# Multi-head cross-attention with input norm and output projection

A Trainium2 kernel in raw Bass, and a series of changes to it. Each change is traced through the code, then its result is given.

The kernel unrolls one list of 14 work items per batch over 8 batches, and every engine walks the same step numbers with fixed lags. PE writes scores to PSUM, DVE takes the negated row maximum, ACT applies the exponential, and DVE turns the probabilities in 32-wide blocks into `blocks`. DMAs carry those blocks into regions of `turned_p`, where ACT rounds a high part, Pool subtracts it to leave a low part, and PE multiplies with the context. One PSUM bank, `ps_m`, is shared by the uses listed in `USES`, numbered by `use_no`. Counting semaphores such as `block_turned`, `landed`, `product`, `bank_made` and `bank_read` order the engines.

## The inputs

The reference program's inputs, by name, type and shape:

~~~text
x: float32 [8, 100, 128]
ctx_1024: float32 [8, 1444, 128]
L0_xattn_wq: float32 [128, 1024]
L0_xattn_wk: float32 [128, 1024]
L0_xattn_wv: float32 [128, 1024]
L0_xattn_wo: float32 [1024, 128]
L0_xattn_norm_w: float32 [128]
~~~

## The kernel

This version passes the check below. Parts that the changes do not touch are left out, as marked.

~~~python
from contextlib import ExitStack
import concourse.bass as bass
from concourse import mybir
F32 = mybir.dt.float32
F32R = mybir.dt.float32r
ALU = mybir.AluOpType
ACT = mybir.ActivationFunctionType
AX = mybir.AxisListType
EPS = 1e-6
DH = 64
P = 128
QD = 32
def bass_two_cross_attentions(nc, x, ctx_in, wq, wk, wv, wo, norm_w, out):
    B, Q, D = x.shape
    S = ctx_in.shape[1]
    H = wq.shape[1] // DH
    HP = H // 2
    R = H * Q
    FULL = S // P
    TAIL = S - FULL * P
    TW = TAIL + 1
    MAIN = FULL * P
    SLOTS = FULL + 1
    RUN = SLOTS * QD
    assert D == P and 3 * TW <= P and R % 2 == 0 and B % 2 == 0 and R == 12 * P + 64 and Q > 96
    LATE = -1
    ITEMS = [0, 1, 2, 3, 4, 5, 6, 7, 8, 9, LATE, 12, 10, 11]
    STEPS = len(ITEMS)
    NG = STEPS // 2
    ODD = ITEMS.index(LATE) // 2
    CHUNKS = [(0, 512), (512, 512), (1024, S - 1024)]
    NC = len(CHUNKS)
    TURN_SLOTS = [(0, 4), (4, 4), (8, 3)]
    DMA_LAG, HI_LAG, LO_LAG, PV_LAG = 3, 5, 5, 7
    STASHED = [1, 3, 6]
    TOTAL = STEPS * B + 2 * ODD + PV_LAG + 2
    LAST_LATE = STEPS * B + ITEMS.index(LATE)
    def item_at(step):
        b, s = divmod(step, STEPS)
        if step < 0 or b > B:
            return None
        item = ITEMS[s]
        return item if (1 <= b if item == LATE else b < B) else None
    def rows(item):
        return Q if item == LATE else min(P, R - P * item)
    def quadrants(item):
        return 2 if rows(item) <= 2 * QD else 4
    UPTO = []
    for step in range(STEPS * (B + 1)):
        UPTO.append((UPTO[-1] if UPTO else 0) + (item_at(step) is not None))
    def upto(step):
        return 0 if step < 0 else UPTO[min(step, len(UPTO) - 1)]
    GROUPS = [(b, g) for b in range(B + 1) for g in range(NG)
              if item_at(STEPS * b + 2 * g) is not None or item_at(STEPS * b + 2 * g + 1) is not None]
    def group_at(step, lag):
        b, s = divmod(step - lag, STEPS)
        return ((b, s // 2) if (b, s // 2) in GROUPS else None), s % 2
    def number(group):
        return GROUPS.index(group)
    def tiles(group, piece):
        b, g = group
        there = [t for t in range(2) if item_at(STEPS * b + 2 * g + t) is not None
                 and quadrants(item_at(STEPS * b + 2 * g + t)) > 2 * piece]
        return (there[0], len(there)) if there else None
    PIECES = [(group, piece) for group in GROUPS for piece in range(2) if tiles(group, piece)]
    def pieces_to(group, piece=1):
        return len([k for k in PIECES if k <= (group, piece)])
    def moves(group, piece):
        if group[1] in STASHED:
            return 4 * piece
        return 8 if tiles(group, piece) else 0
    def landed_value(group, piece):
        same = [k for k in GROUPS if number(k) % 2 == number(group) % 2 and k <= group]
        return 16 * sum(moves(k, piece) for k in same)
    def stashes(group):
        return len([k for k in GROUPS if k[1] in STASHED and k <= group])
    UNITS = []
    for b, g in GROUPS:
        if g != ODD:
            UNITS.append(("pair", b, g))
        else:
            if b >= 1:
                UNITS.append(("late", b - 1, g))
            if b < B:
                UNITS.append(("last", b, g))
    def unit_no(unit):
        return UNITS.index(unit) + 1
    def last_unit_no(group):
        b, g = group
        if g != ODD:
            return unit_no(("pair", b, g))
        return unit_no(("last", b, g)) if b < B else unit_no(("late", b - 1, g))
    def product_at(step):
        group, half = group_at(step, PV_LAG)
        if group is None:
            return None
        b, g = group
        if g != ODD:
            return ("pair", b, g), half, 2
        unit = ("late", b - 1, g) if half == 0 else ("last", b, g)
        return (unit, 0, 1) if unit in UNITS else None
    def finished_at(step):
        had = product_at(step - 1)
        return had[0] if had is not None and had[1] == had[2] - 1 else None
    OUT_HEADS = {(4, "B"): range(0, 4), (5, "B"): range(4, 8), (6, "B"): range(8, 12), (7, "A"): range(12, 16)}
    OUT_STEP = 7
    ROW_STEP = 8
    FIN_STEP = 4
    CTX_STEPS = [11, 12, 13]
    ODD_PAIRS = {(2, "A"): 0, (3, "A"): 1, (8, "B"): 2, (9, "A"): 3, (10, "A"): 4, (10, "B"): 5}
    EVEN_PAIRS = {(0, "A"): 6, (1, "A"): 7}
    SPLIT_STEPS = [4, 5]
    SPLIT_SLOTS = [(0, 6), (6, 11)]
    LO_STEPS = [5, 6]
    CTX0_LO_STEPS = [1, 2]
    STACK_STEP = 4
    LOAD_STEP = 7
    STORE_STEP = 5
    def bank_uses(step, place):
        b, s = divmod(step, STEPS)
        if b == 0:
            if place == "A" and s < HP - 1:
                yield "pair", 0, s + 1
        elif b % 2 == 1:
            if (s, place) in ODD_PAIRS and b + 1 < B:
                yield "pair", b + 1, ODD_PAIRS[s, place]
        elif (s, place) in EVEN_PAIRS and b < B:
            yield "pair", b, EVEN_PAIRS[s, place]
        if (s, place) == (FIN_STEP, "A") and b >= 2:
            yield "final", b - 2, 0
        if (s, place) == (OUT_STEP, "A") and 1 <= b <= B:
            yield "out", b - 1, 0
        if (s, place) == (ROW_STEP, "A") and 1 <= b <= B:
            yield "rows", b - 1, 0
        if s in CTX_STEPS and place == "A" and b + 1 < B:
            yield "ctx", b + 1, CTX_STEPS.index(s)
    USES = [use for step in range(TOTAL) for place in "AB" for use in bank_uses(step, place)]
    def use_no(use):
        return USES.index(use) + 1
    HI_USES = [use for use in USES if use[0] in ("pair", "ctx")]
    def hi_no(use):
        return HI_USES.index(use) + 1
    def head_cols(h):
        at = (h % 2) * HP + h // 2
        return slice(P * at, P * (at + 1))
    stash = nc.dram_tensor("stashed_blocks", [2, P, 4, 2 * RUN], F32).ap()
    with ExitStack() as stack:
        def sb(name, shape, dt=F32):
            return stack.enter_context(nc.sbuf_tensor(name, shape, dt))
        def sem(name):
            return stack.enter_context(nc.semaphore(name))
        ident = sb("ident", [P, P])
        lo_rows = sb("lo_rows", [P, 1])
        hi_rows = sb("hi_rows", [P, 1])
        norm_col = sb("norm_col", [P, 1])
        x_T = sb("x_T", [P, B * Q])
        xn_T = sb("xn_T", [P, B * Q])
        wqk = sb("wqk", [P, H * D])
        wvo = sb("wvo", [P, H * D])
        q_hi = sb("q_hi", [P, 2, R], F32R)
        q_lo = sb("q_lo", [P, 2, R], F32R)
# ... lines 162 to 168 left out
        tails = [sb(f"tails{i}", [P, P]) for i in range(2)]
        neg_max = sb("neg_max", [P, STEPS])
        sums = sb("sums", [P, STEPS])
        late_rinv = sb("late_rinv", [P, 1])
        ones_rows = sb("ones_rows", [P, D])
# ... lines 174 to 181 left out
        result = sb("result", [P, D])
        blocks = sb("blocks", [P, 2, 4, 2, SLOTS, QD])
        with ExitStack() as early:
            def staged(name, shape):
                return early.enter_context(nc.sbuf_tensor(name, shape, F32))
# ... lines 187 to 199 left out
        LO_REGIONS = [0, 1, 3]
        HI_REGIONS = [2, 4]
        def lo_region(group):
            return LO_REGIONS[number(group) % 3]
        def hi_region(group):
            return HI_REGIONS[number(group) % 2]
        def ps(name, banks):
            return stack.enter_context(nc.psum_tensor(name, [P, banks, 512], F32))
# ... lines 208 to 210 left out
        WQK_BANKS = [(0, ps_s[:, 0]), (2, ps_s[:, 2]), (1, ps_o[:, 0]), (3, ps_s[:, 4])]
        PAIR0_BANK = ps_s[:, 0]
        CTX0_BANKS = [ps_s[:, 4], ps_s[:, 5], ps_s[:, 3]]
        WEIGHT_BANKS = [ps_s[:, 4], ps_s[:, 5]]
        WVT_STEPS = {1: 0, 2: 1}
        WVO_STEPS = {3: 0, 4: 1, 5: 2, 6: 3}
# ... lines 217 to 241 left out
        wvT_copied = sem("wvT_copied")
        wvo_made = sem("wvo_made")
        wvo_ready = sem("wvo_ready")
        ctx0_turned = sem("ctx0_turned")
        ctx0_hi = sem("ctx0_hi")
        ctx0_lo = sem("ctx0_lo")
        pair0_made = sem("pair0_made")
        pair0_hi = sem("pair0_hi")
        pair0_lo = sem("pair0_lo")
        scored = sem("scored")
        maxed = sem("maxed")
        exped = sem("exped")
        tail_hi = sem("tail_hi")
        tail_split = sem("tail_split")
        block_turned = sem("block_turned")
        stashed = sem("stashed")
        landed = [[sem(f"landed{piece}_{i}") for i in range(2)] for piece in range(2)]
        rounded = sem("rounded")
        remainder = sem("remainder")
        product = sem("product")
        product_part = sem("product_part")
        product_out = sem("product_out")
        narrow_raw = sem("narrow_raw")
        ones_begun = sem("ones_begun")
        ones_ready = sem("ones_ready")
        inverted = sem("inverted")
        late_inverted = sem("late_inverted")
        bank_made = sem("bank_made")
        bank_hi = sem("bank_hi")
        bank_read = sem("bank_read")
        c_hi_done = sem("c_hi_done")
# ... lines 273 to 279 left out
        def need(eng, semaphore, value):
            if value > 0:
                eng.wait_ge(semaphore, value)
        def of_pair(q, j):
            return q[:, :, 2 * Q * j:2 * Q * (j + 1)].rearrange("p a (h q) -> p h a q", h=2)
        def in_bank(bank):
            return bank[:, 0:4 * Q].rearrange("p (h a q) -> p h a q", h=2, a=2)
        def cT_main(cT, c):
            j0, nj = TURN_SLOTS[c]
            return cT[:, 0:MAIN].rearrange("p (b j i) -> p j b i", b=4, i=QD)[:, j0:j0 + nj]
        def ps_main(bank, c):
            return bank[:, 0:P * TURN_SLOTS[c][1]].rearrange("p (j b i) -> p j b i", b=4, i=QD)
        def cT_tail(cT):
            return cT[:, MAIN:S]
        def ps_tail(bank):
            return bank[:, P * TURN_SLOTS[NC - 1][1]:P * TURN_SLOTS[NC - 1][1] + TAIL]
        def score_tile(step, m):
            at = NC * (step % 2)
            return ps_s[0:m, at:at + NC, :].rearrange("p b n -> p (b n)")[:, 0:S]
        def move(group, a, k):
            t0, nt = tiles(group, a // 2)
            src = blocks[QD * a:QD * (a + 1), number(group) % 2, k, t0:t0 + nt, :, :]
            dst = turned_p[QD * k:QD * (k + 1), lo_region(group), 2 * a + t0:2 * a + t0 + nt, :, :]
            return dst.rearrange("p t s j -> p (t s j)").bitcast(F32), src.rearrange("p t s j -> p (t s j)")
        def of_piece(region, group, piece, n):
            t0, nt = tiles(group, piece)
            return turned_p[:, region].rearrange("p (a t) s j -> p a t (s j)", t=2)[
                :, 2 * piece:2 * piece + 2, t0:t0 + nt, 0:n]
        block = stack.enter_context(nc.Block())
        @block.sync
        def _(sp):
            def load_ctx(b):
                main = ctx_in[b:b + 1, 0:MAIN, :].rearrange("a (p j) d -> p (a j) d", j=FULL)
                sp.dma_start(ctx_raw[:, 0:FULL, :], main).then_inc(ctx_loaded, 16)
                for k in range(3):
                    sp.dma_start(ctx_raw[k * TW:k * TW + TAIL, FULL, :], ctx_in[b, MAIN:S, :])\
                        .then_inc(ctx_loaded, 16)
            sp.dma_start(x_rows[0:Q, :, :], x.rearrange("b q d -> q b d")).then_inc(x_loaded, 16)
            for i in range(2):
                half = slice(512 * i, 512 * (i + 1))
                sp.dma_start(wq_sb[:, half], wq[:, half]).then_inc(wq_loaded[i], 16)
                sp.dma_start(wk_sb[:, half], wk[:, half]).then_inc(wk_loaded[i], 16)
                if i == 0:
                    sp.dma_start(norm_col[:, :], norm_w.rearrange("(d a) -> d a", a=1)).then_inc(norm_loaded, 16)
                    sp.wait_ge(consts_begun, 1)
                    load_ctx(0)
            sp.dma_start(wv_sb[:, :], wv).then_inc(wvo_loaded, 16)
            sp.dma_start(wo_sb[:, :, :], wo.rearrange("(g e) d -> e g d", e=P)).then_inc(wvo_loaded, 16)
            def spread(group):
                b, g = group
                n = number(group)
                sp.wait_ge(block_turned, 2 * upto(STEPS * b + 2 * g + 1))
                if n >= 3:
                    sp.wait_ge(product, last_unit_no(GROUPS[n - 3]))
                elif n == 2:
                    sp.wait_ge(wvo_ready, 4)
                elif n == 0:
                    sp.wait_ge(wqk_ready, 4)
                    sp.wait_ge(xT_copied, 2)
                if g in STASHED:
                    put_away(group)
                    return
                for a in range(4):
                    for k in range(4):
                        if tiles(group, a // 2) is not None:
                            sp.dma_start(*move(group, a, k)).then_inc(landed[a // 2][n % 2], 16)
            def put_away(group):
                at = stashes(group)
                if at > 2:
                    had = [k for k in GROUPS if k[1] in STASHED][at - 3]
                    sp.wait_ge(landed[1][number(had) % 2], landed_value(had, 1))
                sp.dma_start(stash[at % 2].rearrange("p k n -> p (k n)"),
                             blocks[:, number(group) % 2, :, :, :, :].rearrange("p k t s j -> p (k t s j)"))\
                    .then_inc(stashed, 16)
            def bring_back(group):
                at = stashes(group)
                sp.wait_ge(stashed, 16 * at)
                for k in range(4):
                    src = stash[at % 2, :, k, :].rearrange("(a i) n -> i a n", a=4)
                    dst = turned_p[QD * k:QD * (k + 1), lo_region(group), :, :, :]
                    sp.dma_start(dst.rearrange("p (a t) s j -> p a (t s j)", t=2).bitcast(F32), src)\
                        .then_inc(landed[1][number(group) % 2], 16)
            for step in range(TOTAL):
                b, s = divmod(step, STEPS)
                group, half = group_at(step, DMA_LAG)
                if group is not None and half == 0:
                    spread(group)
                elif group is not None and group[1] in STASHED:
                    bring_back(group)
                if s == LOAD_STEP and b + 1 < B:
                    if b:
                        sp.wait_ge(bank_made, use_no(("ctx", b, NC - 1)))
                    else:
                        sp.wait_ge(ctx0_turned, NC)
                    sp.wait_ge(c_lo_done, 2 * (b + 1))
                    sp.wait_ge(stack_steps, 3 * (b + 1))
                    load_ctx(b + 1)
                if s == STORE_STEP and b >= 2:
                    sp.wait_ge(bank_read, use_no(("final", b - 2, 0)))
                    sp.dma_start(out[b - 2, :, :], result[0:Q, :]).then_inc(stored, 16)
            sp.wait_ge(bank_read, use_no(("final", B - 1, 0)))
            sp.dma_start(out[B - 1, :, :], result[0:Q, :]).then_inc(stored, 16)
            sp.wait_ge(stored, 16 * B)
        @block.gpsimd
        def _(pool):
# ... lines 385 to 411 left out
            def stack_tail(b):
                raw = ctx_raw[:, FULL, :]
                dst = c_hi[b % 2][:, FULL, :]
                pool.tensor_copy(tail_a[:, :].bitcast(F32R), raw).then_inc(stack_steps, 1)
                pool.wait_ge(stack_steps, 3 * b + 1)
                pool.tensor_tensor(dst, raw, tail_a[:, :], ALU.subtract).then_inc(stack_steps, 1)
                pool.wait_ge(stack_steps, 3 * b + 2)
                pool.tensor_scalar(tail_a[:, :], tail_a[:, :], hi_rows[:, 0:1], None, ALU.mult)\
                    .then_inc(tail_masked, 1)
                pool.tensor_scalar(dst, dst.bitcast(F32), lo_rows[:, 0:1], None, ALU.mult)\
# ... lines 422 to 427 left out
            def split_tail(step):
# ... lines 429 to 435 left out
                for c in range(2):
                    pool.tensor_copy(t[0:m, c * TW:(c + 1) * TW].bitcast(F32R), src).then_inc(tail_hi, 1)
                pool.wait_ge(tail_hi, 2 * k)
                pool.tensor_tensor(t[0:m, 2 * TW:3 * TW].bitcast(F32R), src, t[0:m, 0:TW],
                                   ALU.subtract).then_inc(tail_split, 1)
            def take_remainder(group, piece):
                if group is None or tiles(group, piece) is None:
                    return
                lo = of_piece(lo_region(group), group, piece, FULL * QD)
                hi = of_piece(hi_region(group), group, piece, FULL * QD)
                pool.wait_ge(rounded, pieces_to(group, piece))
                pool.tensor_tensor(lo, lo.bitcast(F32), hi.bitcast(F32), ALU.subtract).then_inc(remainder, 1)
            def ctx_lo(b, part):
                j0, j1 = SPLIT_SLOTS[part]
                pool.wait_ge(c_hi_done, 2 * b + part + 1)
                pool.tensor_tensor(c_lo[b % 2][:, j0:j1, :], ctx_raw[:, j0:j1, :],
                                   c_hi[b % 2][:, j0:j1, :].bitcast(F32), ALU.subtract).then_inc(c_lo_done, 1)
            for step in range(TOTAL):
# ... lines 454 to 460 left out
                if s == STACK_STEP and 1 <= b < B:
                    if b >= 2:
                        pool.wait_ge(product, unit_no(("late", b - 2, ODD)))
                    pool.wait_ge(ctx_loaded, 64 * (b + 1))
                    stack_tail(b)
# ... lines 466 to 472 left out
        def _(act):
            def copy_wqT(half):
                act.wait_ge(wT_turned, 2 * half + 1)
                act.activation(wqT[:, 512 * half:512 * (half + 1)], WEIGHT_BANKS[0], ACT.Copy).then_inc(wqT_copied, 1)
            def copy_wkT(half):
                act.wait_ge(wT_turned, 2 * half + 2)
                act.activation(wkT[:, 512 * half:512 * (half + 1)], WEIGHT_BANKS[1], ACT.Copy).then_inc(wkT_copied, 1)
            def copy_wqk(k):
                i, bank = WQK_BANKS[k]
                act.wait_ge(wqk_made, k + 1)
                act.activation(wqk[:, 512 * i:512 * (i + 1)], bank, ACT.Copy,
                               scale=norm_col[:, 0:1]).then_inc(wqk_ready, 1)
# ... lines 485 to 510 left out
            def round_bank(step, place):
                b, s = divmod(step, STEPS)
                for use in bank_uses(step, place):
                    what, bb, k = use
                    if what == "pair":
                        act.wait_ge(bank_made, use_no(use))
                        act.activation(of_pair(q_hi, k), in_bank(ps_m[:, 0]), ACT.Copy).then_inc(bank_hi, 1)
                    elif what == "ctx":
                        act.wait_ge(bank_made, use_no(use))
                        t = act.activation(cT_main(cT_hi[bb % 2], k), ps_main(ps_m[:, 0], k), ACT.Copy)
                        if k == NC - 1:
                            t = act.activation(cT_tail(cT_hi[bb % 2]), ps_tail(ps_m[:, 0]), ACT.Copy)
                        t.then_inc(bank_hi, 1)
            def exponential(step):
                item = item_at(step)
                if item is None:
                    return
                m, s = rows(item), step % STEPS
                act.wait_ge(maxed, upto(step))
                need(act, block_turned, 2 * upto(step - 2))
                act.activation(probs[step % 2][0:m, 0:S], score_tile(step, m), ACT.Exp,
                               bias=neg_max[0:m, s:s + 1],
                               accum_out=sums[0:m, s:s + 1]).then_inc(exped, 1)
            def round_piece(group, piece):
                if group is None or tiles(group, piece) is None:
                    return
                n = number(group)
                by = 1 if group[1] in STASHED else piece
                act.wait_ge(landed[by][n % 2], landed_value(group, by))
                if n >= 2:
                    act.wait_ge(product, last_unit_no(GROUPS[n - 2]))
                act.activation(of_piece(hi_region(group), group, piece, RUN),
                               of_piece(lo_region(group), group, piece, RUN).bitcast(F32), ACT.Copy)\
                    .then_inc(rounded, 1)
            def round_ctx(b, part):
                j0, j1 = SPLIT_SLOTS[part]
                act.activation(c_hi[b % 2][:, j0:j1, :], ctx_raw[:, j0:j1, :], ACT.Copy).then_inc(c_hi_done, 1)
            def copy_part(unit):
                first, w = {"pair": (2 * P, 2 * P), "late": (P, Q), "last": (2 * QD, 4 * QD)}[unit[0]]
                act.wait_ge(product, unit_no(unit))
                act.activation(o_part[:, 0:w], ps_o[:, 0, first:first + w], ACT.Copy).then_inc(product_part, 1)
            for step in range(TOTAL):
                b, s = divmod(step, STEPS)
                if step == 0:
                    copy_wqT(1)
                    copy_wkT(1)
                if s == OUT_STEP and b == B:
                    act.wait_ge(bank_read, use_no(("out", B - 1, 0)))
                    act.activation(x1_hi[:, :], x1_T[:, :], ACT.Copy).then_inc(x1_hi_done, 1)
                round_piece(*group_at(step, HI_LAG))
                round_bank(step, "A")
                exponential(step)
                unit = finished_at(step + 1)
                if unit is not None:
                    copy_part(unit)
                round_bank(step, "B")
                if step == 0:
                    copy_wqk(2)
                    copy_wqk(3)
                if step < 2:
                    round_ctx(0, step)
                if s in SPLIT_STEPS and 1 <= b < B:
                    if s == SPLIT_STEPS[0]:
                        act.wait_ge(ctx_loaded, 64 * (b + 1))
                        if b >= 2:
                            act.wait_ge(product, unit_no(("late", b - 2, ODD)))
                    round_ctx(b, SPLIT_STEPS.index(s))
                if step in WVT_STEPS:
# ... lines 579 to 581 left out
                if step in WVO_STEPS:
                    i = WVO_STEPS[step]
                    act.wait_ge(wvo_made, i + 1)
                    act.activation(wvo[:, 512 * i:512 * (i + 1)], ps_o[:, 0], ACT.Copy).then_inc(wvo_ready, 1)
        @block.vector
        def _(dve):
# ... lines 588 to 610 left out
            for i in range(B):
                dve.tensor_scalar(xn_rows[0:Q, i, :], x_rows[0:Q, i, :], stats[0:Q, 5, i:i + 1], None,
                                  ALU.mult).then_inc(xn_ready, 1)
            def lo_part(dst, src, hi):
                return dve.tensor_tensor(dst, src, hi.bitcast(F32), ALU.subtract)
            for c in range(NC):
# ... lines 617 to 657 left out
            def take_out(unit):
                what, b, g = unit
                dve_count = unit_no(unit)
                if what == "late":
# ... lines 662 to 664 left out
                    return
                if g == 0 and b:
                    dve.wait_ge(bank_made, use_no(("out", b - 1, 0)))
                if what == "pair":
# ... lines 669 to 672 left out
                    dve.tensor_tensor(o_norm[:, r0:r0 + 2 * P].rearrange("p (t a j) -> p a t j", a=4, t=2), *a_by_t,
                                      ALU.mult).then_inc(o_normed, 1)
                else:
                    dve.wait_ge(product_part, dve_count)
                    w = 2 * QD
                    dve.tensor_tensor(o_part[:, 0:w], ps_o[:, 0, 0:w], o_part[:, 0:w], ALU.add)\
                        .then_inc(narrow_raw, 1)
# ... lines 680 to 682 left out
            def maximum(step):
                item = item_at(step)
                if item is None:
                    return
                m, s = rows(item), step % STEPS
                dve.wait_ge(scored, upto(step))
                dve.tensor_reduce(neg_max[0:m, s:s + 1], score_tile(step, m), AX.X, ALU.max,
                                  negate=True).then_inc(maxed, 1)
            def turn_blocks(step):
                item = item_at(step)
                if item is None:
                    return
                b, s = divmod(step, STEPS)
                group, t = (b, s // 2), s % 2
                n = number(group)
                m = QD * quadrants(item)
                dst = blocks[0:m, n % 2, :, t, :, :].rearrange("p k s j -> p k (s j)")
                if n >= 2 and GROUPS[n - 2][1] in STASHED:
                    dve.wait_ge(stashed, 16 * stashes(GROUPS[n - 2]))
                elif n >= 2:
                    for piece in range(2):
                        if tiles(GROUPS[n - 2], piece) is not None:
                            dve.wait_ge(landed[piece][n % 2], landed_value(GROUPS[n - 2], piece))
                dve.wait_ge(exped, upto(step))
                dve.transpose(dst[:, :, 0:FULL * QD],
                              probs[step % 2][0:m, 0:MAIN].rearrange("p (k n) -> p k n", k=4))\
                    .then_inc(block_turned, 1)
                dve.wait_ge(tail_split, upto(step))
                dve.transpose(dst[:, :, FULL * QD:RUN], tails[step % 2][0:m, :].rearrange("p (k n) -> p k n", k=4))\
                    .then_inc(block_turned, 1)
            def invert(step):
                item = item_at(step)
                if item is None:
                    return
                m, s = rows(item), step % STEPS
                dve.wait_ge(exped, upto(step))
                dve.reciprocal(probs[step % 2][0:m, S:S + 1], sums[0:m, s:s + 1]).then_inc(inverted, 1)
                if item == LATE:
                    dve.reciprocal(late_rinv[0:m, :], sums[0:m, s:s + 1]).then_inc(late_inverted, 1)
            for step in range(TOTAL):
                b, s = divmod(step, STEPS)
                if step:
                    invert(step - 1)
# ... lines 726 to 729 left out
                unit = finished_at(step + 1)
                if unit is not None:
                    take_out(unit)
                read_bank(step, "B")
        @block.tensor
        def _(pe):
            pe.wait_ge(ident_ready, 1)
            def turn_weights(half):
                for i, (src, loaded) in enumerate(((wq_sb, wq_loaded), (wk_sb, wk_loaded))):
                    pe.wait_ge(loaded[half], 16)
                    if half == 1:
                        pe.wait_ge(ctx0_lo, i + 1)
                    for j in range(4):
                        g = 4 * half + j
                        t = pe.transpose(WEIGHT_BANKS[i][:, P * j:P * (j + 1)], src[:, P * g:P * (g + 1)], ident[:, :])
                    t.then_inc(wT_turned, 1)
            def make_wqk(k):
                i, bank = WQK_BANKS[k]
                pe.wait_ge(wqT_copied, i % 2 + 1)
                pe.wait_ge(wkT_copied, i % 2 + 1)
                for j in range(4):
                    h = 2 * (4 * (i % 2) + j) + i // 2
                    at = slice(DH * (h % 2), DH * (h % 2) + DH)
                    blk = slice(P * (h // 2), P * (h // 2) + P)
                    t = pe.matmul(bank[:, P * j:P * (j + 1)], wqT[at, blk], wkT[at, blk],
                                  start=True, stop=True)
                t.then_inc(wqk_made, 1)
            def turn_x(src, half, done):
                for j in range(4):
                    t = pe.transpose((ps_o, ps_m)[half][:, 0, Q * j:Q * (j + 1)], src[0:Q, 4 * half + j, :],
                                     ident[0:Q, 0:Q])
                t.then_inc(done, 1)
            def make_pair(even, j, bank):
                for i in range(2):
                    t = pe.matmul(bank[:, 2 * Q * i:2 * Q * (i + 1)], wqk[:, head_cols(2 * j + i)],
                                  xn_T[:, Q * even:Q * (even + 2)], start=True, stop=True)
                return t
            turn_weights(0)
            for half in range(2):
                make_wqk(half)
                pe.wait_ge(xn_ready, 4 * (half + 1))
                turn_x(xn_rows, half, xn_turned)
            def turn_ctx(dst, c):
                j0, nj = TURN_SLOTS[c]
                for j in range(j0, j0 + nj):
                    t = pe.transpose(dst[:, P * (j - j0):P * (j - j0 + 1)], ctx_raw[:, j, :], ident[:, :])
                if c == NC - 1:
                    t = pe.transpose(ps_tail(dst), ctx_raw[0:TAIL, FULL, :], ident[0:TAIL, 0:TAIL])
                return t
# ... lines 779 to 784 left out
            for half in range(2):
                pe.wait_ge(xnT_copied, half + 1)
                turn_x(x_rows, half, x_turned)
            def scores(step):
# ... lines 789 to 819 left out
            def bank_free(use):
                need(pe, bank_read, use_no(use) - 1)
            def write_bank(step, place):
                b, s = divmod(step, STEPS)
                for use in bank_uses(step, place):
# ... lines 825 to 838 left out
                    elif what == "final":
                        bank_free(use)
                        pe.wait_ge(product_out, unit_no(("late", bb, ODD)) - normed_before(("late", bb, ODD)))
                        pe.transpose(ps_m[0:Q, 0, 0:D], late_T[:, :], ident[:, :]).then_inc(bank_made, 1)
                heads = OUT_HEADS.get((s, place))
                if heads and 1 <= b <= B:
                    use = ("out", b - 1, 0)
                    if heads[0] == 0:
                        bank_free(use)
                    pe.wait_ge(o_normed, NG * b if heads[-1] == H - 1 else NG * (b - 1) + NG - 2)
                    for h in heads:
                        t = pe.matmul(ps_m[:, 0, 0:Q], wvo[:, head_cols(h)], o_norm[:, Q * h:Q * (h + 1)],
# ... lines 851 to 853 left out
            def normed_before(unit):
                return len([u for u in UNITS[:unit_no(unit)] if u[0] != "late"])
            def out_waits(unit):
                i = UNITS.index(unit)
                if i == 0:
                    pe.wait_ge(wvo_ready, 4)
                    pe.wait_ge(ones_ready, 1)
                    return
                had = UNITS[i - 1]
                if had[0] == "late":
                    pe.wait_ge(product_out, unit_no(had) - normed_before(had))
                else:
                    pe.wait_ge(o_normed, normed_before(had))
            def products(step):
                had = product_at(step)
# ... lines 869 to 906 left out
                if part == parts - 1:
                    t.then_inc(product, 1)
            for step in range(TOTAL):
                scores(step)
# ... lines 911 to 930 left out
                if step in WVO_STEPS:
# ... lines 932 to 934 left out
                    else:
                        pe.wait_ge(wvo_ready, i)
                    for j in range(4):
                        h = 2 * (4 * (i % 2) + j) + i // 2
# ... lines 939 to 942 left out
_INS = ['x', 'ctx_1024', 'L0_xattn_wq', 'L0_xattn_wk', 'L0_xattn_wv', 'L0_xattn_wo', 'L0_xattn_norm_w']
_OUTS = [((8, 100, 128), 'float32')]
def kernel(**inputs):
# ... lines 946 to 951 left out
    for name in _INS:
        a = _np.ascontiguousarray(inputs[name])
        arrays[f"in_{name}_dram"] = a
        args.append(nc.dram_tensor(f"in_{name}_dram", a.shape, _mybir.dt.from_np(a.dtype), kind="ExternalInput").ap())
    for i, (shape, dtype) in enumerate(_OUTS):
        dt = _mybir.dt.from_np(_np.dtype(dtype))
        args.append(nc.dram_tensor(f"out_{i}_dram", shape, dt, kind="ExternalOutput").ap())
# ... lines 959 to 962 left out
~~~

## The check

Each version is built for the chip and then run in the instruction-level simulator with its race detector on. The run must end, and the outputs must be finite and agree with the reference within bounds. A version can fail by a data race (a PSUM bank conflict among them), a semaphore race, a deadlock, NaN or inf, wrong values, a read of memory that it has not written, or a refusal by the build. The simulator fills memory that was never written with NaN and refuses most reads of bytes that still belong to an earlier tile.

## Change 1, to the kernel above

~~~diff
--- before.py
+++ after.py
@@ -32,7 +32,7 @@
     NC = len(CHUNKS)
     TURN_SLOTS = [(0, 4), (4, 4), (8, 3)]
     DMA_LAG, HI_LAG, LO_LAG, PV_LAG = 3, 5, 5, 7
-    STASHED = [1, 3, 6]
+    ACT_MOVES = [(3, 2), (3, 3)]
     TOTAL = STEPS * B + 2 * ODD + PV_LAG + 2
     LAST_LATE = STEPS * B + ITEMS.index(LATE)
     def item_at(step):
@@ -65,15 +65,9 @@
     PIECES = [(group, piece) for group in GROUPS for piece in range(2) if tiles(group, piece)]
     def pieces_to(group, piece=1):
         return len([k for k in PIECES if k <= (group, piece)])
-    def moves(group, piece):
-        if group[1] in STASHED:
-            return 4 * piece
-        return 8 if tiles(group, piece) else 0
     def landed_value(group, piece):
-        same = [k for k in GROUPS if number(k) % 2 == number(group) % 2 and k <= group]
-        return 16 * sum(moves(k, piece) for k in same)
-    def stashes(group):
-        return len([k for k in GROUPS if k[1] in STASHED and k <= group])
+        same = [k for k in GROUPS if number(k) % 2 == number(group) % 2 and k <= group and tiles(k, piece)]
+        return 16 * 8 * len(same)
     UNITS = []
     for b, g in GROUPS:
         if g != ODD:
@@ -115,7 +109,7 @@
     CTX0_LO_STEPS = [1, 2]
     STACK_STEP = 4
     LOAD_STEP = 7
-    STORE_STEP = 5
+    STORE_STEP = 6
     def bank_uses(step, place):
         b, s = divmod(step, STEPS)
         if b == 0:
@@ -143,7 +137,6 @@
     def head_cols(h):
         at = (h % 2) * HP + h // 2
         return slice(P * at, P * (at + 1))
-    stash = nc.dram_tensor("stashed_blocks", [2, P, 4, 2 * RUN], F32).ap()
     with ExitStack() as stack:
         def sb(name, shape, dt=F32):
             return stack.enter_context(nc.sbuf_tensor(name, shape, dt))
@@ -254,7 +247,6 @@
         tail_hi = sem("tail_hi")
         tail_split = sem("tail_split")
         block_turned = sem("block_turned")
-        stashed = sem("stashed")
         landed = [[sem(f"landed{piece}_{i}") for i in range(2)] for piece in range(2)]
         rounded = sem("rounded")
         remainder = sem("remainder")
@@ -336,36 +328,15 @@
                 elif n == 0:
                     sp.wait_ge(wqk_ready, 4)
                     sp.wait_ge(xT_copied, 2)
-                if g in STASHED:
-                    put_away(group)
-                    return
                 for a in range(4):
                     for k in range(4):
-                        if tiles(group, a // 2) is not None:
+                        if tiles(group, a // 2) is not None and (a, k) not in ACT_MOVES:
                             sp.dma_start(*move(group, a, k)).then_inc(landed[a // 2][n % 2], 16)
-            def put_away(group):
-                at = stashes(group)
-                if at > 2:
-                    had = [k for k in GROUPS if k[1] in STASHED][at - 3]
-                    sp.wait_ge(landed[1][number(had) % 2], landed_value(had, 1))
-                sp.dma_start(stash[at % 2].rearrange("p k n -> p (k n)"),
-                             blocks[:, number(group) % 2, :, :, :, :].rearrange("p k t s j -> p (k t s j)"))\
-                    .then_inc(stashed, 16)
-            def bring_back(group):
-                at = stashes(group)
-                sp.wait_ge(stashed, 16 * at)
-                for k in range(4):
-                    src = stash[at % 2, :, k, :].rearrange("(a i) n -> i a n", a=4)
-                    dst = turned_p[QD * k:QD * (k + 1), lo_region(group), :, :, :]
-                    sp.dma_start(dst.rearrange("p (a t) s j -> p a (t s j)", t=2).bitcast(F32), src)\
-                        .then_inc(landed[1][number(group) % 2], 16)
             for step in range(TOTAL):
                 b, s = divmod(step, STEPS)
                 group, half = group_at(step, DMA_LAG)
                 if group is not None and half == 0:
                     spread(group)
-                elif group is not None and group[1] in STASHED:
-                    bring_back(group)
                 if s == LOAD_STEP and b + 1 < B:
                     if b:
                         sp.wait_ge(bank_made, use_no(("ctx", b, NC - 1)))
@@ -531,12 +502,23 @@
                 act.activation(probs[step % 2][0:m, 0:S], score_tile(step, m), ACT.Exp,
                                bias=neg_max[0:m, s:s + 1],
                                accum_out=sums[0:m, s:s + 1]).then_inc(exped, 1)
+            def spread_one(group, half):
+                if group is None or tiles(group, 1) is None:
+                    return
+                b, g = group
+                n = number(group)
+                if half == 0:
+                    act.wait_ge(block_turned, 2 * upto(STEPS * b + 2 * g + 1))
+                    if n >= 3:
+                        act.wait_ge(product, last_unit_no(GROUPS[n - 3]))
+                    elif n == 2:
+                        act.wait_ge(wvo_ready, 4)
+                act.dma_start(*move(group, *ACT_MOVES[half])).then_inc(landed[1][n % 2], 16)
             def round_piece(group, piece):
                 if group is None or tiles(group, piece) is None:
                     return
                 n = number(group)
-                by = 1 if group[1] in STASHED else piece
-                act.wait_ge(landed[by][n % 2], landed_value(group, by))
+                act.wait_ge(landed[piece][n % 2], landed_value(group, piece))
                 if n >= 2:
                     act.wait_ge(product, last_unit_no(GROUPS[n - 2]))
                 act.activation(of_piece(hi_region(group), group, piece, RUN),
@@ -559,6 +541,7 @@
                     act.activation(x1_hi[:, :], x1_T[:, :], ACT.Copy).then_inc(x1_hi_done, 1)
                 round_piece(*group_at(step, HI_LAG))
                 round_bank(step, "A")
+                spread_one(*group_at(step, DMA_LAG))
                 exponential(step)
                 unit = finished_at(step + 1)
                 if unit is not None:
@@ -697,9 +680,7 @@
                 n = number(group)
                 m = QD * quadrants(item)
                 dst = blocks[0:m, n % 2, :, t, :, :].rearrange("p k s j -> p k (s j)")
-                if n >= 2 and GROUPS[n - 2][1] in STASHED:
-                    dve.wait_ge(stashed, 16 * stashes(GROUPS[n - 2]))
-                elif n >= 2:
+                if n >= 2:
                     for piece in range(2):
                         if tiles(GROUPS[n - 2], piece) is not None:
                             dve.wait_ge(landed[piece][n % 2], landed_value(GROUPS[n - 2], piece))
~~~

The change drops the `stash` round trip, sends every group from `blocks` straight to `turned_p`, lets ACT issue two of those moves in `spread_one`, and sets `STORE_STEP` to 6. Two things are to be checked: whether the waits in `spread_one` cover every earlier reader of the `turned_p` space it overwrites, and whether `landed[1]` reaches `landed_value` only when both queues' moves have landed.

`lo_region` cycles three regions, so group n lands where group n-3 lay. `spread` waits for `block_turned`, then for `product` of `GROUPS[n - 3]`, or `wvo_ready` 4 when n is 2. `spread_one` makes these same waits at `half == 0`, and its second move follows on the same queue. Only SP's two waits for n = 0 are absent. There `block_turned` 4 needs `exped` 2; `exponential(1)` stands behind `copy_wqk(3)`, which waits for `wqk_made` 4, and needs `scored` 2, which PE reaches after `turn_x(x_rows, half, x_turned)`. The Trainium skill's page "PSUM — Partial Sum Buffer" makes ScalarE FIFO and matmuls complete in order, so those reads are over.

Piece 1 has 8 moves: SP issues 6 and ACT 2, and `landed_value` counts 16 * 8. For group (0, 5) that piece has no tile, so both sides count none. Group n+2 cannot add early, because `turn_blocks` first waits for group n's value on `landed`. ACT issues group n's second move before the `exponential` of n+2's first item, so that wait can be met. The waits at `half == 0` can be met too: `round_piece` of group n-1 has already waited for that `product`, ACT itself raised `wvo_ready` to 4 by step 6, and an `exponential` in the same step needs that `block_turned` count anyway, except for groups (7, 6) and (8, 5), where there is none and the count needs, of ACT's work, only that of earlier steps.

Verdict: it passes the check.

Result: the version passed the check.

## Change 2, on top of change 1

This one passes the check and is taken as given; a later change starts from it.

~~~diff
--- before.py
+++ after.py
@@ -33,7 +33,7 @@
     TURN_SLOTS = [(0, 4), (4, 4), (8, 3)]
     DMA_LAG, HI_LAG, LO_LAG, PV_LAG = 3, 5, 5, 7
     ACT_MOVES = [(3, 2), (3, 3)]
-    TOTAL = STEPS * B + 2 * ODD + PV_LAG + 2
+    TOTAL = STEPS * B + 2 * ODD + PV_LAG + 3
     LAST_LATE = STEPS * B + ITEMS.index(LATE)
     def item_at(step):
         b, s = divmod(step, STEPS)
~~~

## Change 3, on top of change 2

~~~diff
--- before.py
+++ after.py
@@ -99,7 +99,7 @@
     OUT_HEADS = {(4, "B"): range(0, 4), (5, "B"): range(4, 8), (6, "B"): range(8, 12), (7, "A"): range(12, 16)}
     OUT_STEP = 7
     ROW_STEP = 8
-    FIN_STEP = 4
+    FIN_STEP = 5
     CTX_STEPS = [11, 12, 13]
     ODD_PAIRS = {(2, "A"): 0, (3, "A"): 1, (8, "B"): 2, (9, "A"): 3, (10, "A"): 4, (10, "B"): 5}
     EVEN_PAIRS = {(0, "A"): 6, (1, "A"): 7}
~~~

The change moves the final transpose through `ps_m` from step 4 to step 5 of its batch by setting `FIN_STEP` to 5. Two things are to be checked: whether every use that `bank_free(("out", b - 1, 0))` waits for at `(4, "B")` is issued by PE before that wait, and whether the last batch's `final` use still falls within `TOTAL`.

`USES` runs by step, place A before B. Batch index 0 gives 7 pairs and 3 ctx uses; index 1 gives 6 pairs, out, rows and 3 ctx, 21 in all. At b = 2 two pairs make 23, `("final", 0, 0)` at (5, "A") is use 24, and `("out", 1, 0)` at (7, "A") is use 25. `OUT_HEADS` starts that out use at (4, "B"), where `bank_free` waits for `bank_read` to reach 25 - 1 = 24.

Count 24 is the read of `final`, which needs the transpose that PE issues in step 33 at place A. PE is held in step 32 at place B. `scores(33)` is therefore never issued: DVE stays on `scored`, ACT on `maxed`, and SP at `STORE_STEP` on the same 24. The circle is closed.

The last `final` falls at 14 * 9 + 5 = 131, inside `TOTAL` = 132. A second fault lies behind the first: the transpose would write `ps_m[0:Q, 0, 0:D]` between the head matmuls into `ps_m[:, 0, 0:Q]`. PE stops before issuing either.

Verdict: it deadlocks.

Result: the version deadlocked.

~~~text
DeadlockException: Deadlock detected!
simulate(): machine quiescent with 18 timeline(s) still parked — deadlock:
  core 0 I-1325: parked on SemWait { wait: SyncWait { sync_type: semaphore, id: 154, ant_name: Some("inverted"), wait_mode: sem_ge_imm, wait_value: Some(33), wait_reg: None }, receive_overhead_ns: 35 }
  core 0 I-1326: parked on DeviceAcquire { device: Engine { engine: Pool, component: WAIT_STAGE }, role: OTHER, parts: DeviceParts { mask: 65535, mode: 0 } }
  core 0 I-1328: parked on DeviceAcquire { device: Engine { engine: Pool, component: WAIT_STAGE }, role: OTHER, parts: DeviceParts { mask: 65535, mode: 0 } }
  core 0 I-1330: parked on DeviceAcquire { device: Engine { engine: Pool, component: WAIT_STAGE }, role: OTHER, parts: DeviceParts { mask: 65535, mode: 0 } }
[cut]
~~~

## Change 4, to the kernel above

~~~diff
--- before.py
+++ after.py
@@ -32,7 +32,7 @@
     NC = len(CHUNKS)
     TURN_SLOTS = [(0, 4), (4, 4), (8, 3)]
     DMA_LAG, HI_LAG, LO_LAG, PV_LAG = 3, 5, 5, 7
-    STASHED = [1, 3, 6]
+    STASHED = [0, 1, 2, 3, 4, 6]
     TOTAL = STEPS * B + 2 * ODD + PV_LAG + 2
     LAST_LATE = STEPS * B + ITEMS.index(LATE)
     def item_at(step):
~~~

The change extends `STASHED` from three groups per batch to six, so every group but `ODD` travels through the DRAM buffer `stash`. Two things are to be checked: whether `put_away` overwrites `stash[at % 2]` only after `bring_back` has finished reading it, and whether `landed_value` equals the increments on `landed` wherever stashed and direct groups share a semaphore.

`put_away` writes `stash[at % 2]`. From `at` = 3 it first waits until `landed[1]` holds `landed_value(had, 1)` for the stashed group two earlier, whose `bring_back` read that same half. Those four reads were issued earlier on SP and are counted only when their writes land, so the half is free and the wait needs no later SP work. Each `bring_back` waits for `stashed` 16 * at before the next `put_away` is issued. The stashed groups hold items 0 to 11, all of 128 rows, so the whole slot of `blocks` has been written.

For a stashed group `moves` gives 0 and 4, and `bring_back` issues four DMAs on `landed[1]`. `ODD` issues 8 per piece that has a tile, as counted. When n is stashed, group n+2 adds only after `block_turned` for its second item, hence after `exped` of step start(n) + 5. In that step ACT runs `round_piece` of group n first, which waits for a stashed n's value. When n is `ODD`, `turn_blocks` waits for each piece that has a tile. No later count stands in for an earlier one.

Verdict: it passes the check.

Result: the version passed the check.
